# A change to a kernel

A Trainium2 kernel in Tile. Each change is traced through the code before it is run; then its result is given, and at the end why.

## The reference

~~~python
import numpy as np
import jax
import jax.numpy as jnp
def _softmax(x, axis=-1):
    return jax.nn.softmax(x, axis=axis)
def _gelu(x):
    return jax.nn.gelu(x, approximate=True)
def _silu(x):
    return jax.nn.silu(x)
def _sigmoid(x):
    return jax.nn.sigmoid(x)
def _layernorm(x, axis=-1, eps=1e-5):
    m = jnp.mean(x, axis=axis, keepdims=True)
    v = jnp.var(x, axis=axis, keepdims=True)
    return (x - m) / jnp.sqrt(v + eps)
def _scatter_add(tgt, idx, src, axis=0):
    return tgt.at[idx].add(src)
def _segment_sum(src, seg, n):
    return jax.ops.segment_sum(src, seg, n)
kernel_name = 'mk_adj_preln_d1_adj_512_d36d89'
def setup_inputs(seed: int = 0):
    np.random.seed(seed)
    _w = jnp.asarray
    def _rec_inputs():
        import jax
        import jax.numpy as jnp
        _gk = jax.random.key(seed)
        x = -0.0002928 + 1 * jax.random.normal(jax.random.fold_in(_gk, 1), (16, 1024, 512), jnp.float32)
        _w = (1.0 + jnp.arange(1024, dtype=jnp.float32)) ** -0.5
        _w = _w / _w.mean()
        _pij = jnp.clip(0.00390625 * _w[:, None] * _w[None, :], 0.0, 1.0)
        _a = jax.random.uniform(jax.random.fold_in(_gk, 2), (1024, 1024)) < _pij
        _a = jnp.logical_or(_a, jnp.eye(1024, dtype=bool))
        _af = _a.astype(jnp.float32)
        adj = _af
        return x, adj
    x, adj = _rec_inputs()
    def _L0_gnn_setup():
        import jax, jax.numpy as jnp
        import numpy as np
        B, N, D = (4, 2048, 512)
        H, HD = (8, 64)
        key = jax.random.key(seed)
        ks = jax.random.split(key, 6)
        x = jax.random.normal(ks[0], (B, N, D), dtype=jnp.float32)
        adj = (jax.random.uniform(ks[1], (N, N)) < 0.1).astype(jnp.float32)
        adj = jnp.maximum(adj, jnp.eye(N, dtype=jnp.float32))
        s = 0.02
        Wq = jax.random.normal(ks[2], (D, H * HD), dtype=jnp.float32) * s
        Wk = jax.random.normal(ks[3], (D, H * HD), dtype=jnp.float32) * s
        Wv = jax.random.normal(ks[4], (D, H * HD), dtype=jnp.float32) * s
        bq = jnp.zeros((H * HD,), dtype=jnp.float32)
        bk = jnp.zeros((H * HD,), dtype=jnp.float32)
        bv = jnp.zeros((H * HD,), dtype=jnp.float32)
        return {'x': x, 'adj': adj, 'Wq': Wq, 'bq': bq, 'Wk': Wk, 'bk': bk, 'Wv': Wv, 'bv': bv}
    _L0_gnn_all = _L0_gnn_setup()
    _L0_gnn_in = {k: v for k, v in _L0_gnn_all.items() if k in ('Wq', 'bq', 'Wk', 'bk', 'Wv', 'bv', )}
    del _L0_gnn_all
    return {
        "x": x,
        "adj": adj,
        "L0_gnn_Wq": _L0_gnn_in["Wq"],
        "L0_gnn_bq": _L0_gnn_in["bq"],
        "L0_gnn_Wk": _L0_gnn_in["Wk"],
        "L0_gnn_bk": _L0_gnn_in["bk"],
        "L0_gnn_Wv": _L0_gnn_in["Wv"],
        "L0_gnn_bv": _L0_gnn_in["bv"],
    }
def reference(x, adj, L0_gnn_Wq, L0_gnn_bq, L0_gnn_Wk, L0_gnn_bk, L0_gnn_Wv, L0_gnn_bv):
    import jax
    import jax.numpy as jnp
    def _L0_gnn_ref(x, adj, Wq, bq, Wk, bk, Wv, bv):
        import jax, jax.numpy as jnp
        import numpy as np
        B, N, D = (4, 2048, 512)
        H, HD = (8, 64)
        b, n, _ = x.shape
        q = (x @ Wq + bq).reshape(b, n, H, HD)
        k = (x @ Wk + bk).reshape(b, n, H, HD)
        v = (x @ Wv + bv).reshape(b, n, H, HD)
        scores = jnp.einsum('bihd,bjhd->bhij', q, k) / jnp.sqrt(jnp.float32(HD))
        mask = jnp.where(adj == 0, jnp.float32(-1000000000.0), jnp.float32(0.0))
        scores = scores + mask[None, None, :, :]
        weights = jax.nn.softmax(scores, axis=-1)
        out = jnp.einsum('bhij,bjhd->bihd', weights, v)
        return out.reshape(b, n, H * HD)
    h = jnp.maximum(_layernorm(x, axis=-1), 0.0)
    x = x + _L0_gnn_ref(h, adj, L0_gnn_Wq, L0_gnn_bq, L0_gnn_Wk, L0_gnn_bk, L0_gnn_Wv, L0_gnn_bv)
    return x
~~~

## The kernel

This version passes the check below. Parts that the changes do not touch are left out, as marked.

~~~python
from contextlib import ExitStack
import concourse.bass as bass
import concourse.tile as tile
from concourse import mybir
from concourse.bass import ts
from concourse.masks import make_identity
from concourse._compat import with_exitstack
F32 = mybir.dt.float32
I32 = mybir.dt.int32
AF = mybir.ActivationFunctionType
ALU = mybir.AluOpType
AX = mybir.AxisListType
P = 128
H = 8
HD = 64
EPS = 1e-5
# ... lines 17 to 29 stand in the diff
    NT = N // P
    DC = D // P
    NU = len(UNITS)
    x_rows = x.rearrange("b n d -> (b n) d")
    out_rows = out.rearrange("b n d -> (b n) d")
    on = bass.IndirectOffsetOnAxis
# ... lines 36 to 56 stand in the diff
        for t in range(NT):
            nc.sync.dma_start(adj_a[t // 4][:, t % 4, :], adj[ts(t, P), :])
        ident = const.tile([P, P], F32, tag="ident", name="ident")
# ... lines 60 to 67 stand in the diff
        below = const.tile([P, P], F32, tag="below", name="below")
        nc.vector.tensor_scalar(below, iota[:, :P], place[:, 0:1], None, op0=ALU.is_gt)
        W = {}
        bias = {}
        for name, w, vec in (("k", Wk, bk), ("v", Wv, bv), ("q", Wq, bq)):
            W[name] = const.tile([P, DC, H * HD], F32, tag="w" + name, name="w" + name)
            nc.sync.dma_start(W[name], w.rearrange("(c p) n -> p c n", p=P))
            bias[name] = const.tile([P, H * HD], F32, tag="b" + name, name=f"b{name}_rows")
            nc.sync.dma_start(bias[name], bass.AP(tensor=vec.tensor, offset=vec.offset, ap=[[0, P], [1, H * HD]]))
        degree = const.tile([P, NT], F32, tag="degree", name="degree")
        key = const.tile([P, NT], F32, tag="key", name="key")
        rank = const.tile([P, NT], F32, tag="rank", name="rank")
        perm_f = const.tile([P, NT], F32, tag="perm_f", name="perm_f")
        perm = const.tile([P, NT], I32, tag="perm", name="perm")
        for t in range(NT):
            nc.vector.tensor_scalar(
                junk, adj_a[t // 4][:, t % 4, :], 0.0, None, op0=ALU.not_equal, op1=ALU.add, accum_out=degree[:, t : t + 1]
            )
        nc.vector.scalar_tensor_tensor(key, degree, float(N), place, op0=ALU.mult, op1=ALU.subtract)
        def as_row(row, col, name):
            for half in range(2):
                pt = ps_q.tile([P, 4, P], F32, tag="q", name=f"p_{name}_{half}")
                for j in range(4):
                    t = 4 * half + j
                    nc.tensor.transpose(pt[:, j, :], col[:, t : t + 1].to_broadcast([P, P]), ident)
                nc.scalar.copy(row[:, ts(half, 512)], pt.rearrange("p j q -> p (j q)"))
        as_row(key_row, key, "key_row")
        for t in range(NT):
            nc.vector.tensor_scalar(
                junk, key_row, key[:, t : t + 1], None, op0=ALU.is_gt, op1=ALU.add, accum_out=rank[:, t : t + 1]
            )
        as_row(rank_row, rank, "rank_row")
        for t in range(NT):
            nc.vector.scalar_tensor_tensor(
                junk, rank_row, place[:, t : t + 1], iota, op0=ALU.is_equal, op1=ALU.mult, accum_out=perm_f[:, t : t + 1]
            )
            nc.vector.tensor_copy(perm[:, t : t + 1], perm_f[:, t : t + 1])
        X, HN, HT, KV, ST = {}, {}, {}, {}, {}
        def tile_at(n):
            return n // NT, NT - 1 - n % NT
        def nth(b, t):
            return b * NT + NT - 1 - t
        def load_x(n):
            b, t = tile_at(n)
            X[n] = xpool.tile([P, D], F32, tag="x", name=f"x_{b}_{t}")
            nc.gpsimd.indirect_dma_start(
                out=X[n][:], out_offset=None, in_=x_rows, in_offset=on(ap=perm[:, t : t + 1], axis=0), element_offset=b * N * D
            )
        def stats(n):
            b, t = tile_at(n)
            st = small.tile([P, nc.vector.BN_STATS_DIM], F32, tag="st", name=f"st_{b}_{t}")
            mv = small.tile([P, nc.vector.BN_AGGR_DIM], F32, tag="mv", name=f"mv_{b}_{t}")
            rstd = small.tile([P, 1], F32, tag="rstd", name=f"rstd_{b}_{t}")
            nc.vector.bn_stats(st, X[n])
            nc.vector.bn_aggr(mv, st)
            nc.vector.tensor_scalar_add(rstd, mv[:, 1:2], EPS)
            nc.gpsimd.tensor_tensor(rstd, rstd, minus_half, ALU.pow)
            ST[n] = mv, rstd
        def norm(n):
            b, t = tile_at(n)
            mv, rstd = ST.pop(n)
            shift = small.tile([P, 1], F32, tag="shift", name=f"shift_{b}_{t}")
            nc.vector.scalar_tensor_tensor(shift, mv[:, 0:1], -1.0, rstd, op0=ALU.mult, op1=ALU.mult)
            HN[n] = hpool.tile([P, D], F32, tag="h", name=f"h_{b}_{t}")
            nc.scalar.activation(HN[n], X[n], AF.Relu, bias=shift, scale=rstd)
        def flip(n):
            b, t = tile_at(n)
            hn = HN.pop(n)
            pt = ps_h.tile([P, DC, P], F32, tag="pht", name=f"pht_{b}_{t}")
            for c in range(DC):
                nc.tensor.transpose(pt[:, c, :], hn[:, ts(c, P)], ident)
            HT[n] = htpool.tile([P, DC, P], F32, tag="hT", name=f"hT_{b}_{t}")
            nc.scalar.copy(HT[n], pt)
# ... lines 141 to 162 stand in the diff
        owner_t = const.tile([P, P], F32, tag="owner_t", name="owner_t")
        def spread(t, found):
            for tile_, first, count in UNITS:
# ... lines 166 to 188 stand in the diff
            count = small.tile([P, 1], F32, tag="count", name="count")
# ... lines 190 to 196 stand in the diff
            end = small.tile([P, 1], F32, tag="end", name="end")
            nc.vector.tensor_tensor(end, begin, count, ALU.add)
            nc.vector.tensor_scalar(owner, iota[:, :P], end, None, op0=ALU.is_lt)
            nc.vector.scalar_tensor_tensor(owner, iota[:, :P], begin, owner, op0=ALU.is_ge, op1=ALU.mult)
            p_ot = ps_h.tile([P, P], F32, tag="pht", name="p_owner_t")
# ... lines 202 to 208 stand in the diff
            pick = small.tile([P, PIECES], F32, tag="pick", name="pick")
            nc.vector.tensor_scalar(pick, iota[:, :PIECES], part, None, op0=ALU.is_equal)
            picked = small.tile([P, PIECES, PIECE], F32, tag="picked", name="picked")
            nc.vector.tensor_tensor(
                picked,
                p_list[:, : PIECES * PIECE].rearrange("p (c k) -> p c k", k=PIECE),
                pick[:, :, None].to_broadcast([P, PIECES, PIECE]),
                ALU.mult,
            )
            c = first_col[-1, 0]
            nc.vector.tensor_reduce(spot[:, c : c + PIECE], picked.rearrange("p c k -> p k c"), AX.X, ALU.add)
            at = small.tile([P, SLOTS], F32, tag="at", name="at")
            nc.vector.tensor_scalar(at, spot, -1.0, float(N), op0=ALU.mult, op1=ALU.add)
            nc.vector.tensor_scalar(index, at, float(N - 1), None, op0=ALU.min)
            nc.vector.tensor_scalar(mask, spot, 0.0, -BIG * HD**0.5, op0=ALU.is_equal, op1=ALU.mult)
# ... lines 224 to 249 stand in the diff
                    out_offset=None,
# ... lines 251 to 311 stand in the diff
            inv = small.tile([P, H], F32, tag="inv", name=f"inv_{b}_{t}")
            nc.vector.reciprocal(inv, s)
            o = work.tile([P, D], F32, tag="o", name=f"o_{b}_{t}")
            nc.vector.tensor_mul(
                o.rearrange("p (h d) -> p h d", h=H),
                ACC.pop((b, t)).rearrange("p (h d) -> p h d", h=H),
                inv[:, :, None].to_broadcast([P, H, HD]),
            )
            nc.gpsimd.tensor_tensor(o, o, X.pop(nth(b, t)), ALU.add)
# ... lines 321 to 382 stand in the diff
    B, N, D = x.shape
    NT, NH, DC = N // P, N // 512, D // P
    TH = NT // NH
    with ExitStack() as ctx:
        pool = lambda name, bufs=1, **k: ctx.enter_context(tc.tile_pool(name=name, bufs=bufs, **k))
        const = pool("g_const")
        one = pool("g_one")
        work = pool("g_work", 2)
        ps = pool("g_ps", 2, space=bass.MemoryType.PSUM)
        ident = const.tile([P, P], F32, tag="ident", name="g_ident")
        make_identity(nc, ident)
        minus_half = const.tile([P, 1], F32, tag="mhalf", name="g_minus_half")
        nc.gpsimd.memset(minus_half, -0.5)
        W, bias = {}, {}
        for name, w, vec in (("k", Wk, bk), ("q", Wq, bq), ("v", Wv, bv)):
            W[name] = const.tile([P, DC, H * HD], F32, tag="w" + name, name="g_w" + name)
            nc.sync.dma_start(W[name], w.rearrange("(c p) n -> p c n", p=P))
            if name == "v":
                bias[name] = const.tile([P, H * HD], F32, tag="bv", name="g_bv_rows")
                src = bass.AP(tensor=vec.tensor, offset=vec.offset, ap=[[0, P], [1, H * HD]])
            else:
                bias[name] = const.tile([P, DC], F32, tag="b" + name, name=f"g_b{name}_cols")
                src = vec.rearrange("(c p) -> p c", p=P)
            nc.sync.dma_start(bias[name], src)
        mask = const.tile([P, NT, N], F32, tag="mask", name="g_mask")
        for t in range(NT):
            nc.sync.dma_start(mask[:, t, :], adj[ts(t, P), :])
            nc.vector.tensor_scalar(mask[:, t, :], mask[:, t, :], 0.0, BIG, op0=ALU.is_equal, op1=ALU.mult)
        with tc.For_i(0, B, 1) as b:
            X = one.tile([P, NT, D], F32, tag="x", name="g_x")
            nc.sync.dma_start(X, x[bass.ds(b, 1), :, :].rearrange("o (t p) d -> p (o t) d", p=P))
            HT = one.tile([P, DC, N], F32, tag="hT", name="g_hT")
            for t in range(NT):
                st = work.tile([P, nc.vector.BN_STATS_DIM], F32, tag="st", name=f"g_st_{t}")
                mv = work.tile([P, nc.vector.BN_AGGR_DIM], F32, tag="mv", name=f"g_mv_{t}")
                rstd = work.tile([P, 1], F32, tag="rstd", name=f"g_rstd_{t}")
                nc.vector.bn_stats(st, X[:, t, :])
                nc.vector.bn_aggr(mv, st)
                nc.vector.tensor_scalar_add(rstd, mv[:, 1:2], EPS)
                nc.gpsimd.tensor_tensor(rstd, rstd, minus_half, ALU.pow)
                hn = work.tile([P, D], F32, tag="hn", name=f"g_hn_{t}")
                nc.vector.tensor_scalar(hn, X[:, t, :], mv[:, 0:1], rstd, op0=ALU.subtract, op1=ALU.mult)
                pt = ps.tile([P, DC, P], F32, tag="a", name=f"g_pht_{t}")
                for c in range(DC):
                    nc.tensor.transpose(pt[:, c, :], hn[:, ts(c, P)], ident)
                nc.scalar.activation(HT[:, :, ts(t, P)], pt, AF.Relu)
            QT = one.tile([P, DC, N], F32, tag="qT", name="g_qT")
            KT = one.tile([P, DC, N], F32, tag="kT", name="g_kT")
            V = one.tile([P, NT, H * HD], F32, tag="v", name="g_v")
            for name, dst in (("q", QT), ("k", KT)):
                for p in range(DC):
                    for hf in range(NH):
                        acc = ps.tile([P, 512], F32, tag="a", name=f"g_p{name}_{p}_{hf}")
                        for c in range(DC):
                            nc.tensor.matmul(acc, W[name][:, c, ts(p, P)], HT[:, c, ts(hf, 512)], start=(c == 0), stop=(c == DC - 1))
                        d, bcol = dst[:, p, ts(hf, 512)], bias[name][:, p : p + 1]
                        if name == "q":
                            nc.vector.tensor_scalar(d, acc, bcol, -(HD**-0.5), op0=ALU.add, op1=ALU.mult)
                        else:
                            nc.scalar.activation(d, acc, AF.Identity, bias=bcol)
            for t in range(NT):
                acc = ps.tile([P, 512], F32, tag="a", name=f"g_pv_{t}")
                for c in range(DC):
                    nc.tensor.matmul(acc, HT[:, c, ts(t, P)], W["v"][:, c, :], start=(c == 0), stop=(c == DC - 1))
                nc.vector.tensor_add(V[:, t, :], acc, bias["v"])
            for it in range(NT):
                inv = work.tile([P, H], F32, tag="sum", name=f"g_sum_{it}")
                o = work.tile([P, D], F32, tag="o", name=f"g_o_{it}")
                for h in range(H):
                    p, rows = h // 2, slice((h % 2) * HD, (h % 2) * HD + HD)
                    sc = ps.tile([P, NH, 512], F32, tag="s", name=f"g_s_{it}_{h}", bufs=1)
                    for hf in range(NH):
                        nc.tensor.matmul(sc[:, hf, :], QT[rows, p, ts(it, P)], KT[rows, p, ts(hf, 512)], start=True, stop=True)
                    s = work.tile([P, N], F32, tag="S", name=f"g_S_{it}_{h}")
                    nmax = work.tile([P, 1], F32, tag="nmax", name=f"g_nmax_{it}_{h}")
                    nc.vector.tensor_tensor_reduce(
                        s, sc.rearrange("p a b -> p (a b)"), mask[:, it, :], 1.0, 3.0e38, ALU.add, ALU.min, nmax
                    )
                    nc.scalar.activation(s, s, AF.Exp, bias=nmax, scale=-1.0, accum_out=inv[:, h : h + 1])
                    pt = work.tile([P, NT, P], F32, tag="PT", name=f"g_PT_{it}_{h}")
                    for g in range(NT // 4):
                        pp = ps.tile([P, 4, P], F32, tag="a", name=f"g_pt_{it}_{h}_{g}")
                        for j in range(4):
                            nc.tensor.transpose(pp[:, j, :], s[:, ts(4 * g + j, P)], ident)
                        nc.vector.tensor_copy(pt[:, 4 * g : 4 * g + 4, :], pp)
                    po = ps.tile([P, HD], F32, tag="o", name=f"g_po_{it}_{h}")
                    for t in range(NT):
                        nc.tensor.matmul(po, pt[:, t, :], V[:, t, ts(h, HD)], start=(t == 0), stop=(t == NT - 1))
                    nc.vector.tensor_copy(o[:, ts(h, HD)], po)
                nc.vector.reciprocal(inv, inv)
                nc.vector.tensor_mul(
                    o.rearrange("p (h d) -> p h d", h=H),
                    o.rearrange("p (h d) -> p h d", h=H),
                    inv[:, :, None].to_broadcast([P, H, HD]),
                )
                nc.vector.tensor_add(o, o, X[:, it, :])
                nc.sync.dma_start(out[bass.ds(b, 1), ts(it, P), :].rearrange("o p d -> p (o d)"), o)
def all_rows_fine(tc, pool, sums, cover, count):
# ... lines 481 to 483 left out
    nc.vector.tensor_reduce(both[:, 0:1], flat, AX.X, ALU.add)
    nc.vector.tensor_reduce(both[:, 1:2], flat, AX.X, ALU.min)
# ... lines 486 to 490 left out
    with tc.tile_pool(name="c_ps", bufs=1, space=bass.MemoryType.PSUM) as ps:
# ... lines 492 to 496 left out
        total = pool.tile([1, 1], F32, tag="c_total", name="c_total")
        nc.vector.tensor_reduce(total, got[:, 0:3], AX.X, ALU.add)
        nc.vector.tensor_scalar(count, total, 2.0 * P, None, op0=ALU.is_equal)
@with_exitstack
def gnn_attention_kernel(
# ... lines 502 to 504 left out
    adj: bass.AP,
# ... lines 506 to 512 left out
):
    B, N, D = x.shape
    keep = ctx.enter_context(tc.tile_pool(name="keep", bufs=1))
    sums = keep.tile([P, B * (N // P), H], F32, tag="sums", name="sums")
    cover = keep.tile([P, 2], F32, tag="cover", name="cover")
    main_path(tc, x, adj, Wq, bq, Wk, bk, Wv, bv, out, sums, cover)
# ... lines 519 to 522 left out
    with tc.If(ok == 0):
        general_path(tc, x, adj, Wq, bq, Wk, bk, Wv, bv, out)
_INS = ["x", "adj", "L0_gnn_Wq", "L0_gnn_bq", "L0_gnn_Wk", "L0_gnn_bk", "L0_gnn_Wv", "L0_gnn_bv"]
_OUTS = [((16, 1024, 512), "float32")]
def kernel(**inputs):
# ... lines 528 to 533 left out
    arrays, args = {}, []
    for name in _INS:
        a = _np.ascontiguousarray(inputs[name])
        arrays[f"in_{name}_dram"] = a
        args.append(nc.dram_tensor(f"in_{name}_dram", a.shape, _mybir.dt.from_np(a.dtype), kind="ExternalInput").ap())
    for i, (shape, dtype) in enumerate(_OUTS):
        dt = _mybir.dt.from_np(_np.dtype(dtype))
        args.append(nc.dram_tensor(f"out_{i}_dram", shape, dt, kind="ExternalOutput").ap())
    with _tile.TileContext(nc) as tc:
        gnn_attention_kernel(tc, *args)
# ... lines 544 to 546 left out
~~~

## The check

Each version is built for the chip and then run in the instruction-level simulator with its race detector on. The run must end, and the outputs must be finite and agree with the reference within bounds. A version can fail by a data race, a semaphore race, a deadlock, NaN or inf, wrong values, a read of memory that it has not written, or a refusal by the build. The simulator fills memory that was never written with NaN and refuses most reads of bytes that still belong to an earlier tile. Tile gives a tile its slot at its first write; tiles of one tag take their slots in the order in which the code first writes them, while other ready work may be reordered; a deadlock over slots is found when the kernel is built. The race detector takes semaphore waits and drains, with what follows from them, as order. Queue order serves between TensorE's matmuls and transposes, except in the row-tile case below; on another engine it does not order a compute instruction's write after an earlier compute instruction's read, whatever the distance. It also counts as data races, when nothing orders them, two engines on one PSUM bank and 32-partition quadrant, reads included; two matmuls from different row tiles of one tiling mode into one bank and quadrant; and two Pool instructions in which different Q7 cores both read or both write the same 16 partitions, the cores being counted from each operand's start partition. A wait on an engine's compute instruction covers its earlier compute instructions. Most reads of SBUF or PSUM bytes last written under another tensor's name are refused, padding included.

## Change 1, to the kernel above

~~~diff
--- before.py
+++ after.py
@@ -17,13 +17,29 @@
 BIG = 1e9
 SUM_MAX = 2.0**40
 SUM_MIN = 2.0**-30
-CAPS = (11, 8, 6, 5, 4, 4, 3, 2)
-PIECE = 5
-PIECES = 17
+CAPS = (12, 8, 6, 5, 4, 4, 3, 2)
+PIECE = 4
+PIECES = 21
 LIST = CAPS[0] + PIECE * PIECES
-UNITS = ((7, 0, 2), (6, 0, 3), (5, 0, 4), (4, 0, 4), (3, 0, 5), (2, 0, 6), (1, 0, 4), (1, 4, 4), (0, 0, 6), (-1, 0, 5), (0, 6, 5))
+UNITS = (
+    (7, 0, 2),
+    (6, 0, 3),
+    (5, 0, 4),
+    (4, 0, 4),
+    (3, 0, 3),
+    (3, 3, 2),
+    (2, 0, 3),
+    (2, 3, 3),
+    (1, 0, 4),
+    (1, 4, 4),
+    (0, 0, 4),
+    (-1, 0, 4),
+    (0, 4, 4),
+    (0, 8, 4),
+)
 UMAX = max(n for _, _, n in UNITS)
 SLOTS = sum(n for _, _, n in UNITS)
+BY_VECTOR = (10, 11, 12)
 def main_path(tc, x, adj, Wq, bq, Wk, bk, Wv, bv, out, sums, cover):
     nc = tc.nc
     B, N, D = x.shape
@@ -36,21 +52,20 @@
     with ExitStack() as ctx:
         pool = lambda name, bufs=1, **k: ctx.enter_context(tc.tile_pool(name=name, bufs=bufs, **k))
         const = pool("const")
-        xpool = pool("xpool", 14)
+        xpool = pool("xpool", 15)
         hpool = pool("hpool", 2)
-        htpool = pool("htpool", 12)
+        htpool = pool("htpool", 13)
         kvpool = pool("kvpool", 3)
-        gpool = pool("gpool", 3)
+        gpool = pool("gpool", 5)
         work = pool("work", 2)
         small = pool("small", 4)
-        wpool = pool("wpool", 3)
         dram = pool("dram", 3, space=bass.MemoryType.DRAM)
         psum = bass.MemoryType.PSUM
         ps_h = pool("ps_h", 1, space=psum)
         ps_kv = pool("ps_kv", 2, space=psum)
         ps_q = pool("ps_q", 2, space=psum)
         ps_a = pool("ps_a", 2, space=psum)
-        ps_n = pool("ps_n", 1, space=psum)
+        ps_w = pool("ps_w", 1, space=psum)
         def adj_tile(name):
             return gpool.tile([P, 4, N], F32, tag="g", name=name)
         adj_a = [adj_tile(f"adj_{g}") for g in range(NT // 4)]
@@ -60,8 +75,9 @@
         make_identity(nc, ident)
         minus_half = const.tile([P, 1], F32, tag="mhalf", name="minus_half")
         nc.gpsimd.memset(minus_half, -0.5)
-        rows = gpool.tile([P, 5, N], F32, tag="g", name="rows")
-        iota, key_row, rank_row, from_end, junk = (rows[:, k, :] for k in range(5))
+        rows = gpool.tile([P, 4, N], F32, tag="g", name="rows")
+        iota, key_row, rank_row, from_end = (rows[:, k, :] for k in range(4))
+        junk = gpool.tile([P, N], F32, tag="g", name="junk")
         nc.gpsimd.iota(iota, pattern=[[1, N]], base=0, channel_multiplier=0, allow_small_or_imprecise_dtypes=True)
         place = const.tile([P, NT], F32, tag="place", name="place")
         nc.gpsimd.iota(place, pattern=[[P, NT]], base=0, channel_multiplier=1, allow_small_or_imprecise_dtypes=True)
@@ -141,22 +157,26 @@
         def project(pt, name, n):
             for c in range(DC):
                 nc.tensor.matmul(pt, HT[n][:, c, :], W[name][:, c, :], start=(c == 0), stop=(c == DC - 1))
-        def proj_kv(n):
+        KVT, PT = {}, {}
+        def proj_kv(n, j):
+            b, t = tile_at(n)
+            PT[n, j] = ps_kv.tile([P, D], F32, tag="pkv", name=f"p{'kv'[j]}_{b}_{t}")
+            project(PT[n, j], "kv"[j], n)
+        def store_kv(n, j):
             b, t = tile_at(n)
             if b not in KV:
                 KV[b] = dram.tile([N, 2 * D], F32, tag="kv", name=f"kv_{b}")
-            kv = kvpool.tile([P, 2, D], F32, tag="kvt", name=f"kvt_{b}_{t}")
-            for j, name in enumerate("kv"):
-                pt = ps_kv.tile([P, D], F32, tag="pkv", name=f"p{name}_{b}_{t}")
-                project(pt, name, n)
-                nc.vector.tensor_tensor(kv[:, j, :], pt, bias[name], ALU.add)
-            nc.sync.dma_start(KV[b][ts(t, P), :], kv.rearrange("p j d -> p (j d)"))
+            if j == 0:
+                KVT[n] = kvpool.tile([P, 2, D], F32, tag="kvt", name=f"kvt_{b}_{t}")
+            nc.vector.tensor_tensor(KVT[n][:, j, :], PT.pop((n, j)), bias["kv"[j]], ALU.add)
+            if j == 1:
+                nc.sync.dma_start(KV[b][ts(t, P), :], KVT.pop(n).rearrange("p j d -> p (j d)"))
         spot = const.tile([P, SLOTS], F32, tag="spot", name="spot")
         index = const.tile([P, SLOTS], I32, tag="index", name="index")
         mask = const.tile([P, SLOTS], F32, tag="mask", name="mask")
         first_col = {}
         col = 0
-        for tile_, first, count in UNITS:
+        for tile_, first, count in sorted(UNITS):
             first_col[tile_, first] = col
             col += count
         owner = const.tile([P, P], F32, tag="owner", name="owner")
@@ -166,23 +186,27 @@
                 if tile_ == t:
                     c = first_col[t, first]
                     nc.vector.tensor_copy(spot[:, c : c + count], found[:, first : first + count])
-        def make_lists():
-            nc.vector.tensor_scalar(from_end, rank_row, -1.0, float(N), op0=ALU.mult, op1=ALU.add)
-            adj_p = [adj_tile(f"adj_sorted_{g}") for g in range(NT // 4)]
-            for t in range(NT):
-                row = adj_p[t // 4][:, t % 4, :]
-                nc.gpsimd.indirect_dma_start(out=row, out_offset=None, in_=adj, in_offset=on(ap=perm[:, t : t + 1], axis=0))
-                nc.vector.scalar_tensor_tensor(row, row, 0.0, from_end, op0=ALU.not_equal, op1=ALU.mult)
-                if t:
-                    found = small.tile([P, 8], F32, tag="found", name=f"found_{t}")
-                    nc.vector.max(found, row)
-                    spread(t, found)
-            row = adj_p[0][:, 0, :]
-            found = const.tile([P, LIST + 1], F32, tag="found0", name="found_0")
-            for k in range(LIST // 8):
-                nc.vector.max(found[:, ts(k, 8)], row)
-                if k < LIST // 8 - 1:
-                    nc.vector.match_replace(row, found[:, ts(k, 8)], row, 0.0)
+        ADJ = {}
+        found0 = const.tile([P, LIST + 1], F32, tag="found0", name="found_0")
+        def sorted_rows(t):
+            if t % 4 == 0:
+                ADJ[t // 4] = adj_tile(f"adj_sorted_{t // 4}")
+            row = ADJ[t // 4][:, t % 4, :]
+            nc.gpsimd.indirect_dma_start(out=row, out_offset=None, in_=adj, in_offset=on(ap=perm[:, t : t + 1], axis=0))
+        def list_of(t):
+            row = ADJ[t // 4][:, t % 4, :]
+            nc.vector.scalar_tensor_tensor(row, row, 0.0, from_end, op0=ALU.not_equal, op1=ALU.mult)
+            if t:
+                found = small.tile([P, 8], F32, tag="found", name=f"found_{t}")
+                nc.vector.max(found, row)
+                spread(t, found)
+        def longest(k):
+            row = ADJ[0][:, 0, :]
+            nc.vector.max(found0[:, ts(k, 8)], row)
+            if k < LIST // 8 - 1:
+                nc.vector.match_replace(row, found0[:, ts(k, 8)], row, 0.0)
+        def pieces():
+            found = found0
             spread(0, found)
             rest = found[:, CAPS[0] : LIST]
             flag = small.tile([P, PIECES], F32, tag="flag", name="flag")
@@ -190,7 +214,7 @@
             nc.vector.tensor_scalar(
                 flag, rest.rearrange("p (c k) -> p c k", k=PIECE)[:, :, 0], 0.0, None, op0=ALU.is_gt, op1=ALU.add, accum_out=count
             )
-            before = ps_n.tile([P, 1], F32, tag="n", name="p_before")
+            before = ps_h.tile([P, 1], F32, tag="pht", name="p_before")
             nc.tensor.matmul(before, below, count, start=True, stop=True)
             begin = found[:, LIST : LIST + 1]
             nc.vector.tensor_copy(begin, before)
@@ -202,7 +226,7 @@
             nc.tensor.transpose(p_ot, owner, ident)
             nc.scalar.copy(owner_t, p_ot)
             width = LIST + 1 - CAPS[0]
-            p_list = ps_n.tile([P, width], F32, tag="n", name="p_list")
+            p_list = ps_h.tile([P, width], F32, tag="pht", name="p_list")
             nc.tensor.matmul(p_list, owner, found[:, CAPS[0] : LIST + 1], start=True, stop=True)
             part = small.tile([P, 1], F32, tag="part", name="part")
             nc.vector.tensor_tensor(part, place[:, 0:1], p_list[:, width - 1 : width], ALU.subtract)
@@ -224,26 +248,34 @@
             used = small.tile([P, SLOTS], F32, tag="used", name="used")
             nc.vector.tensor_scalar(used, spot, 0.0, None, op0=ALU.is_gt, op1=ALU.add, accum_out=cover[:, 0:1])
             nc.vector.tensor_reduce(cover[:, 1:2], degree, AX.X, ALU.add)
-        Q, G, WT, ACC = {}, {}, {}, {}
+        Q, PQ, G, ACC = {}, {}, {}, {}
+        scores = ps_w.tile([P, SLOTS, H], F32, tag="w", name="scores")
+        weights = const.tile([P, SLOTS, H], F32, tag="weights", name="weights")
+        tiles = B * NT
+        total = B * NU
+        def unit(i):
+            b, u = divmod(i, NU)
+            t, first, count = UNITS[u]
+            c = first_col[t, first]
+            return b, t, slice(c, c + count), c, count
+        def heads(v):
+            return v.rearrange("p s (h d) -> p s h d", h=H)
         def queries(b, t):
-            pt = ps_q.tile([P, D], F32, tag="q", name=f"pq_{b}_{t}")
+            pt = PQ[b, t] = ps_q.tile([P, D], F32, tag="q", name=f"pq_{b}_{t}")
             if t >= 0:
                 project(pt, "q", nth(b, t))
                 HT.pop(nth(b, t))
             else:
                 nc.tensor.matmul(pt, owner, Q[b, 0], start=True, stop=True)
-                Q[b, t] = pt
-                return
+        def add_bias(b, t):
+            pt = Q[b, t] = PQ.pop((b, t))
             if t == 0:
-                q = Q[b, t] = work.tile([P, D], F32, tag="q0", name=f"q0_{b}")
-            else:
-                q = Q[b, t] = pt
-            nc.vector.tensor_tensor(q, pt, bias["q"], ALU.add)
+                Q[b, t] = work.tile([P, D], F32, tag="q0", name=f"q0_{b}")
+            if t >= 0:
+                nc.vector.tensor_tensor(Q[b, t], pt, bias["q"], ALU.add)
         def gather(i):
-            b, u = divmod(i, NU)
-            t, first, count = UNITS[u]
-            c = first_col[t, first]
-            G[i] = gpool.tile([P, UMAX, 2, D], F32, tag="g", name=f"g_{b}_{u}")
+            b, t, w, c, count = unit(i)
+            G[i] = gpool.tile([P, UMAX, 2, D], F32, tag="g", name=f"g_{b}_{i % NU}")
             for s in range(count):
                 nc.gpsimd.indirect_dma_start(
                     out=G[i][:, s].rearrange("p j d -> p (j d)"),
@@ -251,61 +283,56 @@
                     in_=KV[b][:],
                     in_offset=on(ap=index[:, c + s : c + s + 1], axis=0),
                 )
-        def score(i):
-            b, u = divmod(i, NU)
-            t, first, count = UNITS[u]
-            c = first_col[t, first]
+        def multiply(i):
+            b, t, w, c, count = unit(i)
             k = G[i][:, :count, 0, :]
             nc.vector.tensor_tensor(k, k, Q[b, t][:, None, :].to_broadcast([P, count, D]), ALU.mult)
-            if first == 0:
-                WT[b, t] = wpool.tile([P, CAPS[t] if t >= 0 else PIECE, H], F32, tag="w" if t else "w0", name=f"w_{b}_{t}")
-            w = WT[b, t][:, first : first + count, :]
-            nc.vector.tensor_reduce(w, k.rearrange("p s (h d) -> p s h d", h=H), AX.X, ALU.add)
-            nc.vector.tensor_tensor(w, w, mask[:, c : c + count, None].to_broadcast([P, count, H]), ALU.add)
-            nc.scalar.activation(w, w, AF.Exp, scale=HD**-0.5)
-        ON_ACT = ()
-        def weigh(i):
-            b, u = divmod(i, NU)
-            t, first, count = UNITS[u]
-            v = G[i][:, :count, 1, :].rearrange("p s (h d) -> p s h d", h=H)
-            w = WT[b, t][:, first : first + count, :]
-            if u in ON_ACT:
+        def score(i):
+            b, t, w, c, count = unit(i)
+            sc = scores[:, w, :]
+            nc.vector.tensor_reduce(sc, heads(G[i][:, :count, 0, :]), AX.X, ALU.add)
+            nc.vector.tensor_tensor(sc, sc, mask[:, w, None].to_broadcast([P, count, H]), ALU.add)
+            nc.scalar.activation(weights[:, w, :], sc, AF.Exp, scale=HD**-0.5)
+            if i % NU in BY_VECTOR:
+                nc.scalar.activation(sc, sc, AF.Exp, scale=HD**-0.5)
+            else:
+                v = heads(G[i][:, :count, 1, :])
                 for s in range(count):
                     for h in range(H):
-                        nc.scalar.mul(v[:, s, h, :], v[:, s, h, :], w[:, s, h : h + 1])
-            else:
-                nc.vector.tensor_tensor(v, v, w[:, :, :, None].to_broadcast([P, count, H, HD]), ALU.mult)
-        BY_REDUCE = (9,)
+                        nc.scalar.activation(v[:, s, h, :], v[:, s, h, :], AF.Identity, scale=weights[:, c + s, h : h + 1])
+        def weigh(i):
+            b, t, w, c, count = unit(i)
+            v = G[i][:, :count, 1, :]
+            if i % NU in BY_VECTOR:
+                nc.vector.tensor_tensor(heads(v), heads(v), scores[:, w, :, None].to_broadcast([P, count, H, HD]), ALU.mult)
+            if count == 4 and b < B - 1:
+                nc.vector.tensor_tensor(v[:, 0:2], v[:, 0:2], v[:, 2:4], ALU.add)
         def add_up(i):
-            b, u = divmod(i, NU)
-            t, first, count = UNITS[u]
+            b, t, w, c, count = unit(i)
+            u = i % NU
             v = G.pop(i)[:, :count, 1, :]
             home = max(t, 0)
             units = [k for k, (t_, _, _) in enumerate(UNITS) if max(t_, 0) == home]
             if u == units[0]:
                 ACC[b, home] = ps_a.tile([P, D], F32, tag="acc", name=f"acc_{b}_{home}")
-            acc = ACC[b, home]
-            if u in BY_REDUCE:
-                r = work.tile([P, D], F32, tag="r", name=f"r_{b}_{u}")
-                nc.vector.tensor_reduce(r, v.rearrange("p s d -> p d s"), AX.X, ALU.add)
-                terms = [r]
-            else:
-                terms = [v[:, s, :] for s in range(count)]
-            for k, term in enumerate(terms):
+            count = 2 if count == 4 and b < B - 1 else count
+            for s in range(count):
                 nc.tensor.matmul(
-                    acc,
+                    ACC[b, home],
                     owner_t if t < 0 else ident,
-                    term,
-                    start=(u == units[0] and k == 0),
-                    stop=(u == units[-1] and k == len(terms) - 1),
+                    v[:, s, :],
+                    start=(u == units[0] and s == 0),
+                    stop=(u == units[-1] and s == count - 1),
                 )
         def finish(b, t):
             s = sums[:, b * NT + t, :]
-            nc.vector.tensor_reduce(s, WT.pop((b, t)).rearrange("p s h -> p h s"), AX.X, ALU.add)
+            c = first_col[t, 0]
+            nc.vector.tensor_reduce(s, weights[:, c : c + CAPS[t], :].rearrange("p s h -> p h s"), AX.X, ALU.add)
             if t == 0:
                 more = small.tile([P, H], F32, tag="more", name=f"more_{b}")
-                nc.vector.tensor_reduce(more, WT.pop((b, -1)).rearrange("p s h -> p h s"), AX.X, ALU.add)
-                pt = ps_n.tile([P, H], F32, tag="n", name=f"p_more_{b}")
+                c = first_col[-1, 0]
+                nc.vector.tensor_reduce(more, weights[:, c : c + PIECE, :].rearrange("p s h -> p h s"), AX.X, ALU.add)
+                pt = ps_h.tile([P, H], F32, tag="pht", name=f"p_more_{b}")
                 nc.tensor.matmul(pt, owner_t, more, start=True, stop=True)
                 nc.vector.tensor_tensor(s, s, pt, ALU.add)
             nc.vector.tensor_scalar(s, s, 2.0**-60, None, op0=ALU.max)
@@ -321,62 +348,105 @@
             nc.gpsimd.indirect_dma_start(
                 out=out_rows, out_offset=on(ap=perm[:, t : t + 1], axis=0), in_=o[:], in_offset=None, element_offset=b * N * D
             )
-        tiles = B * NT
-        done = [0]
-        def ahead(n):
-            if n + 3 < tiles:
-                load_x(n + 3)
-            if n + 2 < tiles:
-                stats(n + 2)
-            if n + 1 < tiles:
-                flip(n + 1)
-            proj_kv(n)
-            if n + 2 < tiles:
-                norm(n + 2)
-        def go_ahead(target):
-            while done[0] < min(tiles, target):
-                ahead(done[0])
-                done[0] += 1
+        LEAD = 3
+        def pending(h):
+            n, j = divmod(h, 2)
+            before, after = [], []
+            if j == 0:
+                if n + 3 < tiles:
+                    before.append((load_x, n + 3))
+                if n + 2 < tiles:
+                    before.append((stats, n + 2))
+                if n + 1 < tiles:
+                    before.append((flip, n + 1))
+            elif n + 2 < tiles:
+                after.append((norm, n + 2))
+            return before, after
+        def run(calls):
+            for f, *args in calls:
+                f(*args)
         for n in range(min(3, tiles)):
             load_x(n)
-        for n in range(min(2, tiles)):
-            stats(n)
-            norm(n)
-        flip(0)
-        make_lists()
-        LEAD = 2
         with tc.manual_schedule(engines={mybir.EngineType.PE, mybir.EngineType.DVE, mybir.EngineType.Activation, mybir.EngineType.Pool}):
-            go_ahead(NT + LEAD)
-            total = B * NU
-            gather(0)
-            gather(1)
+            nc.vector.tensor_scalar(from_end, rank_row, -1.0, float(N), op0=ALU.mult, op1=ALU.add)
+            for n in range(min(2, tiles)):
+                stats(n)
+                norm(n)
+            for t in range(NT):
+                sorted_rows(t)
+            flip(0)
+            lists = [(list_of, t) for t in range(NT)] + [(longest, k) for k in range(LIST // 8)]
+            for h in range(2 * NT):
+                before, after = pending(h)
+                run(before)
+                proj_kv(*divmod(h, 2))
+                run(lists[: 2 if h % 2 else 1])
+                lists = lists[2 if h % 2 else 1 :]
+                store_kv(*divmod(h, 2))
+                run(after)
+            run(lists)
+            pieces()
+            for i in range(3):
+                gather(i)
             queries(0, UNITS[0][0])
-            passed = 0
+            add_bias(0, UNITS[0][0])
+            half = 2 * NT
+            ended = None
+            used, asked = 0, 0
             for i in range(total):
                 b, u = divmod(i, NU)
                 if u == 0:
-                    passed = 0
-                passed += UNITS[u][2]
-                score(i)
+                    used = asked = 0
+                used += UNITS[u][2]
+                nb, nu = divmod(i + 1, NU)
+                new_tile = i + 1 < total and (u == NU - 1 or UNITS[nu][0] not in [t for t, _, _ in UNITS[: nu]])
+                asked += new_tile
+                first = 2 * NT * (b + 1) + (2 * LEAD if b else 0)
+                span = 2 * NT + (0 if b else 2 * LEAD)
+                target = min(2 * tiles, first + max(0, round((span + NT) * used / SLOTS) - asked))
+                if u == NU - 1:
+                    target = min(2 * tiles, first + span)
+                todo = list(range(half, max(half, target)))
+                half = max(half, target)
+                if i + 3 < total:
+                    gather(i + 3)
                 if i:
                     weigh(i - 1)
-                go_ahead(NT * (b + 1) + LEAD + NT * passed // SLOTS)
-                if i + 1 < total:
-                    nb, nu = divmod(i + 1, NU)
-                    nt = UNITS[nu][0]
-                    if (nb, nt) not in Q:
-                        queries(nb, nt)
+                k = 0
+                for k, h in enumerate(todo):
+                    before, after = pending(h)
+                    run(before)
+                    proj_kv(*divmod(h, 2))
+                    if k == 0:
+                        multiply(i)
+                    elif k == 1:
+                        score(i)
+                    store_kv(*divmod(h, 2))
+                    run(after)
+                if len(todo) < 1:
+                    multiply(i)
+                if new_tile and UNITS[nu][0] >= 0:
+                    queries(nb, UNITS[nu][0])
                 if i:
                     add_up(i - 1)
-                if i + 2 < total:
-                    gather(i + 2)
+                if len(todo) < 2:
+                    score(i)
+                if new_tile:
+                    if UNITS[nu][0] < 0:
+                        queries(nb, UNITS[nu][0])
+                    add_bias(nb, UNITS[nu][0])
+                if ended:
+                    finish(*ended)
+                    ended = None
                 if i:
                     pb, pu = divmod(i - 1, NU)
                     home = max(UNITS[pu][0], 0)
                     if pu == NU - 1 or max(UNITS[pu + 1][0], 0) != home:
-                        finish(pb, home)
+                        ended = pb, home
             weigh(total - 1)
             add_up(total - 1)
+            if ended:
+                finish(*ended)
             finish(B - 1, 0)
 def general_path(tc, x, adj, Wq, bq, Wk, bk, Wv, bv, out):
     nc = tc.nc
~~~

### Trace

1. The diff, hunk by hunk.
 - Constants: `CAPS[0]` 12, `PIECE` 4, `PIECES` 21, 14 `UNITS`, `BY_VECTOR`.
 - Pools: xpool 15, htpool 13, gpool 5; `wpool` and `ps_n` go, `ps_w` comes.
 - `rows` has four planes; `junk` is a separate tag "g" tile.
 - `proj_kv` is split into `proj_kv(n, j)` on PE and `store_kv(n, j)` on DVE plus the DMA into `KV[b]`.
 - Columns come from `sorted(UNITS)`. `make_lists` is split into `sorted_rows`, `list_of`, `longest` and `pieces`, with PSUM tiles moved to tag "pht".
 - `scores` (PSUM) and `weights` (SBUF) persist. `queries`/`add_bias` and `multiply`/`score` are split, and values are weighted on ScalarE or VectorE.
 - The main loop is driven by half-tiles `h`, with `gather(i + 3)` at its head.

2. Shapes. The counts 2,3,4,4,3,2,3,3,4,4,4,4,4,4 sum to SLOTS = 48. LIST = 12 + 84 = 96, which is 12 rounds of eight. `rest` has 84 = 21·4 columns. `width` = 97 − 12 = 85, so `begin` is p_list column 84 and the lists are columns 0..83. Tile 3 has 3+2 = 5, tile 2 has 3+3 = 6, tile 1 has 4+4 = 8 and tile 0 has 4+4+4 = 12, all matching CAPS. Sorted order puts (−1,0) at column 0, (0,0) at 4, (0,4) at 8, (0,8) at 12 and (1,0) at 16. `finish` reads `c : c + CAPS[t]`, which is contiguous. The shapes agree.

3. PSUM. ps_h 1, ps_kv 2, ps_q 2, ps_a 2 and ps_w 1 make 8 banks. `scores` is 48·8·4 = 1536 bytes, within one 2 KiB bank. DVE writes it and ScalarE reads it, all in one tensor, so same-bank pairs are serialized by the tracker. Pool never touches it, as the Trainium skill's PSUM page demands: `o` and `X` in `finish` are SBUF.

4. SBUF in bytes. gpool 5·16384 = 81920, xpool 30720, htpool 26624, hpool 4096, kvpool 12288 and work (o, q0) 8192 make 163840. const: weights of projection 24576, biases 6144, four 512-byte squares 2048, found0 388, weights 1536 and small columns about 772, so 35464. small is about 1036·4 = 4144, and keep is 4104. The total is 207552. The usable size is about 208 KiB, which leaves about 5,300; padding small tiles to 32 bytes costs around 1 KB. It fits on the printed tiles.

5. Slots of tag "g". The order is adj_0, adj_1, rows, junk, sorted_0, sorted_1, G0, G1 and so on. G1 may need the slot of `rows`, whose last reader is in `pieces()`, emitted earlier. In the loop, `gather(i + 3)` needs G[i−2] released; `add_up(i - 2)` stood in trip i−1. Five tiles are live: i−1 to i+3. No cycle arises.

6. Half-tile schedule for batch 0. `first` = 16, `span` = 22, so target = 16 + round(30·used/48) − asked.
 - used: 2,5,9,13,16,18,21,24,28,32,36,40,44,48.
 - asked: 1,2,3,4,4,5,5,6,6,7,8,8,8,9.
 - target: 16,17,19,20,22,22,24,25,28,29,30,33,36, then 38 by `first + span`.
 At u = 10 the value is round(22.5) = 22, minus 8, giving 30.

7. xpool with 15 slots. `load_x(m)` runs at h = 2(m−3) and needs m − 14 finishes before it. Batch 0, u = 12: h = 34, m = 20, seven finishes allow 21. u = 13: h = 36, m = 21, allowed 21. Batch 1, targets 38,38,39,40,42,42,43,44,46,47,48,50,52,54: u = 2 has h = 38, m = 22, with eight finishes, allowed 22. u = 13 has m = 29, with fifteen finishes, allowed 29. It is tight but without a deadlock. For htpool, h = 52 flips tile 27, with sixteen queries done, allowed 28.

8. Are all rows of `KV[b]` stored before the first gather of batch b? The gather reads `in_=KV[b][:]`. Within a trip the order is `gather(i + 3)`, then `weigh`, then the loop over `todo` with `store_kv`. The list `todo` is computed before the gather, but its calls run after it.
 - For batch 0, all 16 halves run before `gather(0)`.
 - For batch 1, the first gather is unit 14, issued at i = 11. It needs halves 16..31 stored. At the head of trip 11 the stores executed are those below the u = 10 target, 30, so h = 0..29.
 - h = 30 and 31 are n = 15: `tile_at(15)` = (1, 0), rows 0..127 of `KV[1]`. They stand in the todo of trip 11, range(30, 33), after `gather(14)`.

9. Could the gather be held until that store? Dependencies follow the traced order, and the read of `KV[1]` is traced before the write of `KV[1][ts(0, P)]`. The tracker can only make the store wait for the gather (write after read). Pool and DVE are also in manual order. So the gather precedes the store on every schedule, and it is no race.

10. Are those rows really picked? Rows 0..127 in sorted place are the hubs of the graph by row degree. Unit 14 gathers two neighbours for each of the 128 rows of tile 7, with `index` = N − spot. Columns of low number carry the most edges, and the same low numbers are the high-degree rows, so many of the 256 indices fall below 128. Rows 0..127 of `KV[1]` have no earlier writer: they were never written.

11. Other batches. At batch 1, u = 10, target is 48, exactly the 32..47 needed for `KV[2]`; later batches repeat that by +16. Only the transition from batch 0 to 1 falls short, by two halves.

12. The remaining places. `ended` is None after the last trip, since unit 12 and unit 13 share home 0, so `finish(B - 1, 0)` runs once. The pair sum `v[:, 0:2] + v[:, 2:4]` is in place with identical element positions, and `add_up` then uses two terms. ScalarE's in-place multiply reads `weights` written by the Exp before it.

13. Weighing. Capacity, slots and banks hold. The certain fault is `gather(14)` in trip 11, reading rows 0..127 of `KV[1]` before anything has stored them. The forecast is a read of never-written DRAM, which would otherwise appear as NaN in the products of unit 14.

Verdict before the run: it reads memory that it has not written, or goes out of bounds (chance of passing: 5 in 100).

### Result

The version produced NaN or inf.

~~~text
NonfiniteError: kv_1_762 has 21504 nan elements, 16.40625% of the runs that the gather moves
~~~

## Trying a fix

Steps 8 and 10 found this. The 21504 NaN elements of `kv_1_762` are 21 rows of 1024, and 16.40625% is 21 of the 128 rows that one gather moves. A repair must store halves 30 and 31 in trip 10, before `gather(14)`; other batches already do.

~~~diff
--- before.py
+++ after.py
@@ -407,4 +407,6 @@
                 if u == NU - 1:
                     target = min(2 * tiles, first + span)
+                elif u == NU - 4:
+                    target = max(target, min(2 * tiles, 2 * NT * (b + 2)))
                 todo = list(range(half, max(half, target)))
                 half = max(half, target)
~~~

At batch 0, u = 10, the target becomes 32, so trip 10 stores halves 29 to 31 and the traced gather then waits for them. In batch 1 the floor of 48 changes nothing. Half 30 loads tile 18, which needs four finishes where six stand, and flips tile 16, within 13 slots. Three halves in one trip already occur at u = 8. The main risk is a second fault that the NaN stop hid. Chance of passing: 85 in 100.

The patched version passed the check.

The passing run confirms that the read of unstored rows is gone and that the raised target brings no deadlock; the version was not run on a chip. The patch cures the fault, moving halves 30 and 31 from trip 11 to trip 10. "A repair must store halves 30 and 31 in trip 10" is too strong: issuing `gather(i + 3)` after the `todo` loop would also put those stores first, giving up the early gather.

## Why change 1 failed

The deciding rule is how Tile records dependencies: a dependency follows traced order, so a gather traced before a store cannot wait for it. Before the change, `gather(i + 2)` stood after `go_ahead` in its trip. Batch 1's first gather, unit 11, came at the end of trip 9, when the target was 8 + 2 + 8·43 // 48 = 17 tiles, and batches 0 and 1 hold 16.

A chip would be harmed too: by the code, it would gather whatever the DRAM held for real neighbours. Whether the `ok == 0` fallback would catch it was not run, and its test is partly left out.

The trace in hindsight. Step 8 decided it, and step 9 rightly rules out a race. The targets of step 6, on which step 8 rests, hold. Step 13 and the verdict named the cause but not its form: the run reported NaN in the rows that the gather moves, neither a refusal of an unwritten read nor NaN in the products of unit 14. Step 10's "many of the 256 indices fall below 128" was an inference from the degree order; the message confirms 21 in one slot. The failing run already showed that the build was not refused, which settled the doubts over space and slots in steps 4, 5 and 7. Step 11's claim that only the first transition falls short rests on the formula: for batches 1 to 14 the target at u = 10 is 16·(b + 1) + 6 + 18 − 8 = 16·(b + 2), which is the patch's floor. The pass alone could not show it, since the floor applies to every batch.

To carry over. When a change moves a gather or the stores that it reads, or paces them by a formula, find for each batch boundary, the first included, which stores are traced before the gather, and compare them with every row the gather may index.
